# A change to a kernel

A Trainium2 kernel in raw Bass. Each change is traced through the code before it is run; then its result is given, and at the end why.

## The inputs

From the reference program:

~~~python
kernel_name = 'mk_hybrid_d1_jaxref_r4_8c7cec'
~~~

The reference program's inputs, by name, type and shape:

~~~text
L0_attn_a_x: float32 [4, 1024, 256]
L0_attn_a_Wd_q_w: float32 [256, 128]
L0_attn_a_Wd_q_b: float32 [128]
L0_attn_a_Wu_q_w: float32 [128, 256]
L0_attn_a_Wu_q_b: float32 [256]
L0_attn_a_Wq_r_w: float32 [128, 256]
L0_attn_a_Wq_r_b: float32 [256]
L0_attn_a_Wk_r_w: float32 [256, 256]
L0_attn_a_Wk_r_b: float32 [256]
L0_attn_a_Wd_kv_w: float32 [256, 128]
L0_attn_a_Wd_kv_b: float32 [128]
L0_attn_a_Wu_k_w: float32 [128, 256]
L0_attn_a_Wu_k_b: float32 [256]
L0_attn_a_Wu_v_w: float32 [128, 256]
L0_attn_a_Wu_v_b: float32 [256]
L0_attn_a_Wo_w: float32 [256, 256]
L0_attn_a_Wo_b: float32 [256]
L0_attn_b_W_x: float32 [256, 256]
L0_attn_b_W_z: float32 [256, 256]
L0_attn_b_W_params: float32 [96, 256]
L0_attn_b_conv_w: float32 [256, 1, 4]
L0_attn_b_W_dt: float32 [256, 64]
L0_attn_b_b_dt: float32 [256]
L0_attn_b_A_log: float32 [256, 16]
L0_attn_b_D_param: float32 [256]
L0_attn_b_W_out: float32 [256, 256]
L0_ffn_W_fc: float32 [1024, 256]
L0_ffn_W_proj: float32 [256, 1024]
~~~

## The kernel

This version passes the check below. Parts that the changes do not touch are left out, as marked.

~~~python
import numpy as np
from contextlib import ExitStack
import concourse.bass as bass
from concourse import mybir
F32 = mybir.dt.float32
BF16 = mybir.dt.bfloat16
I32 = mybir.dt.int32
ALU = mybir.AluOpType
ACT = mybir.ActivationFunctionType
AX_X = mybir.AxisListType.X
P = 128
B, S, D = 4, 1024, 256
T = B * S
TW = 512
NT = T // TW
TPB = S // TW
DC = D // P
# ... lines 18 to 20 left out
G = 4
NG = H // G
QT = S // P
FF = 4 * D
FC = FF // P
R = 64
NS = 16
TAPS = 4
EPS = 1e-5
SOFTMAX_SCALE = 1.0 / float(np.sqrt(np.float32(H + LAT + LAT)))
Q_PARTS = (0, 0, 1, 1, 0, 2)
K_PARTS = (0, 1, 0, 1, 2, 0)
SROWS = len(Q_PARTS) * HD
MROWS = SROWS + 3
# ... lines 35 to 61 left out
        self.nc, self.ctx = nc, ctx
    def sb(self, name, shape, dt=F32):
        return self.ctx.enter_context(self.nc.sbuf_tensor(name, shape, dt))
    def bank(self, name):
        return self.ctx.enter_context(self.nc.psum_tensor(name, [P, TW], F32))
    def sem(self, name):
        return self.ctx.enter_context(self.nc.semaphore(name))
def project(nc, io, xT, vT, split_scr, q_stack, k_stack):
    CHUNKS = 2 * DC
    with ExitStack() as ctx:
# ... lines 72 to 89 left out
        xn = m.sb("xn", [P, 2, DC, TW])
# ... lines 91 to 102 left out
        mean_ready, centred, squared = m.sem("mean_ready"), m.sem("centred"), m.sem("squared")
        var_ready, rs_guess, rs_step, normed = m.sem("var_ready"), m.sem("rs_guess"), m.sem("rs_step"), m.sem("normed")
        proj_ready, latent_kept, rotated = m.sem("proj_ready"), m.sem("latent_kept"), m.sem("rotated")
        summed, high_kept, mid_kept = m.sem("summed"), m.sem("high_kept"), m.sem("mid_kept")
# ... lines 107 to 119 left out
        UNITS = 16
# ... lines 121 to 167 left out
        def _(pe):
# ... lines 169 to 171 left out
            def turn(b, half):
                t = b * 2 + half
                pe.wait_ge(x_in[half], b * 16 + 16)
                for c in range(DC):
                    pe.wait_ge(x_kept, t * DC + c + 1)
                    for j in range(TW // P):
                        mm = nc.tensor.transpose(tr_bank[c][:, j * P:(j + 1) * P],
                                                 xin[:, half, j, c * P:(c + 1) * P], ident[:])
                    mm.then_inc(transposed, 1)
            def mean(b, half):
# ... lines 182 to 184 left out
                for c in range(DC):
                    mm = nc.tensor.matmul(mean_bank[:], mean_w[:], xT[:, c, bass.ds(t * TW, TW)],
                                          start=(c == 0), stop=(c == DC - 1))
                mm.then_inc(mean_ready, 1)
            def var(b, half):
                t = b * 2 + half
                pe.wait_ge(squared, t * DC + DC)
                pe.wait_ge(rs_step, t * 3 + 1)
                for c in range(DC):
                    mm = nc.tensor.matmul(var_bank[:], mean_w[:], sq[:, c], start=(c == 0), stop=(c == DC - 1))
                mm.then_inc(var_ready, 1)
            def project_unit(t, half, u):
# ... lines 197 to 207 left out
                bank = proj[u % 4]
                if u < 2:
                    products = [(bank[:], (wdq, wdkv)[u][:, k], xn[:, half, k]) for k in range(DC)]
                elif u >= 14:
                    for j in range(2):
                        tok = slice((2 * (u - 14) + j) * P, (2 * (u - 14) + j + 1) * P)
                        mm = nc.tensor.matmul(bank[:, j * D:(j + 1) * D], ct[:, 1, tok], wv[:], start=True, stop=True)
# ... lines 215 to 224 left out
                for k, (to, w, x) in enumerate(products):
                    mm = nc.tensor.matmul(to, w, x, start=(k == 0), stop=(k == len(products) - 1))
# ... lines 227 to 298 left out
        def _(dve):
# ... lines 300 to 325 left out
            def rotate(t, half, u):
                side, c = 1 - u % 2, u // 2
                n = t * 12 + 3 * u + 2
                bias = bcol[:, 2 + 6 * side + 3 * c:5 + 6 * side + 3 * c]
# ... lines 330 to 389 left out
def attend(nc, io, vT, split_scr, q_stack, k_stack, o_scr):
    NGT = B * NG
    UNITS = G * QT * 2
# ... lines 393 to 396 left out
    with ExitStack() as ctx:
# ... lines 398 to 410 left out
        score_bank = [m.ctx.enter_context(nc.psum_tensor(f"score_bank{i}", [P, 2, TW], F32)) for i in range(2)]
# ... lines 412 to 465 left out
        def _(pool):
# ... lines 467 to 477 left out
            def split(g, h):
# ... lines 479 to 502 left out
        def _(pe):
# ... lines 504 to 514 left out
            def scores(g, r, s, pair):
                pe.wait_ge(probs_ready, g * 2 * STEPS + 2 * s + pair + 1)
                qh, kt = s // QT, s % QT
                for j in (2 * pair, 2 * pair + 1):
                    mm = nc.tensor.matmul(score_bank[pair][:, j % 2], ks[r][0:MROWS, j, kt * P:(kt + 1) * P],
# ... lines 520 to 547 left out
            def pv(g, r, s):
# ... lines 549 to 554 left out
                for j in range(G):
                    mm = nc.tensor.matmul(o_bank[32 * j:32 * j + 32, :], vg[r][:, kt, j], probs[:, s % 2, j],
# ... lines 557 to 559 left out
            for n in range(HU):
# ... lines 561 to 563 left out
                for kh in range(2):
                    mm = nc.tensor.matmul(score_bank[n % 2][:, kh], qs[0][0:SROWS, half, j, qt * P:(qt + 1) * P],
# ... lines 566 to 575 left out
        def _(act):
            act.sem_inc(probs_ready, 2)
            def body(g, r, it, with_next):
                for s in range(STEPS):
                    act.wait_ge(pv_done, g * STEPS + (3 * STEPS + s - 1))
                    for pair in range(2):
                        act.wait_ge(scores_ready, g * 2 * STEPS + 2 * s + pair + 2)
                        nc.scalar.activation(probs[:, s % 2, 2 * pair:2 * pair + 2], score_bank[pair][:], ACT.Exp,
                                             scale=SOFTMAX_SCALE).then_inc(probs_ready, 1)
# ... lines 585 to 636 left out
class Norm:
# ... lines 638 to 643 left out
        self.set, self.mean_ready, self.centred, self.squared, self.var_ready, self.guessed, self.stepped, self.normed = (
            m.sem(n + tag) for n in ("norm_set", "mean_ready", "centred", "squared", "var_ready", "guessed",
                                     "stepped", "normed"))
# ... lines 647 to 665 left out
    def mean(self, nc, pe, t, at=None):
        pe.wait_ge(self.centred, t * DC + DC)
        for c in range(DC):
            mm = nc.tensor.matmul(self.mean_bank[:], self.mean_w[:], self.tile(c, t, at), start=(c == 0), stop=(c == DC - 1))
        mm.then_inc(self.mean_ready, 1)
    def centre(self, nc, dve, t, at=None):
# ... lines 672 to 681 left out
    def var(self, nc, pe, t):
        pe.wait_ge(self.squared, t * DC + DC)
        pe.wait_ge(self.stepped, t * 3 + 1)
        for c in range(DC):
            mm = nc.tensor.matmul(self.var_bank[:], self.mean_w[:], self.sq[:, c], start=(c == 0), stop=(c == DC - 1))
        mm.then_inc(self.var_ready, 1)
# ... lines 688 to 706 left out
def merge_heads(nc, io, xT, o_scr, recip_scr, xn, more_loads):
    with ExitStack() as ctx:
# ... lines 709 to 723 left out
        recips_ready, spread, divided, out_ready, x_new = (m.sem(n) for n in ("recips_ready", "spread", "divided", "out_ready", "mh_x_new"))
# ... lines 725 to 751 left out
        def _(pe):
            pe.wait_ge(consts_in, 48)
            pe.wait_ge(by_head_in, 16)
            def tile(b, half):
# ... lines 756 to 763 left out
                for c in range(DC):
                    pe.wait_ge(x_new, t * DC + c + 1)
                    for k in range(DC):
                        mm = nc.tensor.matmul(out_bank[c][:], wo[:, k, c * P:(c + 1) * P], o_n[:, half, k],
# ... lines 768 to 811 left out
def feed_weights(m, io, tag):
    wfc, wpr, xn = m.sb("wfc" + tag, [P, DC, FF]), m.sb("wpr" + tag, [P, FC, D]), m.sb("xn" + tag, [P, DC, T])
    return wfc, wpr, xn, [(wfc[:], io["W_fcT"].rearrange("(c p) f -> p c f", p=P)),
                          (wpr[:], io["W_projT"].rearrange("(f p) d -> p f d", p=P))]
def feed_forward(nc, io, xT, tag, given=None, out=None, xn_scan=None, more_loads=()):
    BANKS = 4
    MEAN, VAR, TURN = 2, 5, (5, 7)
    with ExitStack() as ctx:
        m = Mem(nc, ctx)
        wfc, wpr, xn, loads = given or feed_weights(m, io, tag)
# ... lines 822 to 832 left out
        y_bank = [m.bank(f"y_bank{c}" + tag) for c in range(DC)]
        turn_bank = norm.mean_bank
        more_in = m.sem("more_in" + tag)
        weights_in, hid_ready, relu_ready, hid_kept, y_ready, fired, x_new = (
            m.sem(n + tag) for n in ("weights_in", "hid_ready", "relu_ready", "hid_kept", "y_ready", "fired", "x_new"))
# ... lines 838 to 851 left out
        def _(sp):
# ... lines 853 to 859 left out
            if out is not None:
# ... lines 861 to 865 left out
                sp.wait_ge(sent, 16 * NT + 16)
# ... lines 867 to 870 left out
        def _(pe):
# ... lines 872 to 878 left out
            def project(t, f):
                pe.wait_ge(hid_kept, t * FC + f + 1 + BANKS)
                for c in range(DC):
                    if f == 0:
                        pe.wait_ge(x_new, t * DC + c + 1)
                    mm = nc.tensor.matmul(y_bank[c][:], wpr[:, f, c * P:(c + 1) * P], hid[:, f],
                                          start=(f == 0), stop=(f == FC - 1))
                    if f == FC - 1:
                        mm.then_inc(y_ready, 1)
            def turn(t, pair):
                pe.wait_ge(x_new, t * DC + 2 * DC)
                pe.wait_ge(x_kept, t * 2 + pair + 1)
                for j in range(2):
                    for c in range(DC):
                        mm = nc.tensor.transpose(turn_bank[:, (j * DC + c) * P:(j * DC + c + 1) * P],
                                                 made[:, c, (2 * pair + j) * P:(2 * pair + j + 1) * P], ident[:])
                mm.then_inc(turned, 1)
            def tile(t, with_last, with_next):
                pe.wait_ge(norm.normed, t * DC + 2 * DC)
                for f in range(FC):
                    pe.wait_ge(hid_kept, t * FC + f + 1)
                    for c in range(DC):
                        mm = nc.tensor.matmul(hid_bank[f % BANKS][:], wfc[:, c, f * P:(f + 1) * P],
                                              xn[:, c, bass.ds(t * TW, TW)], start=(c == 0), stop=(c == DC - 1))
                    mm.then_inc(hid_ready, 1)
# ... lines 904 to 911 left out
                    if f in TURN and with_last:
                        if with_next:
                            pe.wait_ge(norm.centred, t * DC + 3 * DC)
# ... lines 915 to 926 left out
        def _(act):
# ... lines 928 to 933 left out
            def keep_turned(t, pair):
                act.wait_ge(sent, t * 16 + 16)
                act.wait_ge(turned, t * 2 + pair + 1)
                nc.scalar.activation(x_out[:, 2 * pair:2 * pair + 2], turn_bank[:].rearrange("p (j d) -> p j d", j=2),
                                     ACT.Copy).then_inc(x_kept, 1)
            def tile(t, with_last, with_next):
                for f in range(FC):
                    act.wait_ge(hid_ready, t * FC + f + 1)
                    act.wait_ge(hid_kept, t * FC + f + BANKS - 1)
                    nc.scalar.activation(relu[:, f % 2], hid_bank[f % BANKS][:], ACT.Relu).then_inc(relu_ready, 1)
# ... lines 944 to 957 left out
        def _(dve):
            norm.start_dve(nc, dve)
            dve.sem_inc(hid_kept, BANKS)
            dve.sem_inc(x_new, DC)
# ... lines 962 to 964 left out
            def tile(t, with_last, with_next):
                for f in range(FC):
                    dve.wait_ge(relu_ready, t * FC + f + 1)
                    nc.vector.scalar_tensor_tensor(hid[:, f], hid_bank[f % BANKS][:], 0.0, relu[:, f % 2],
                                                   ALU.max, ALU.mult).then_inc(hid_kept, 1)
# ... lines 970 to 974 left out
                if for_scan:
                    norm.centre(nc, dve, NT + 1, 1)
                n = t * DC * LIF_STEPS
                for k in range(LIF_STEPS):
                    for c in range(DC):
                        if k == 0:
                            dve.wait_ge(y_ready, t * DC + c + 1)
                            nc.vector.tensor_scalar(count[:, c], y_bank[c][:], THETA[0], None, ALU.is_gt)\
                                .then_inc(fired, 1)
                        else:
                            dve.wait_ge(fired, n + DC * (k - 1) + c + 1)
                            nc.vector.scalar_tensor_tensor(count[:, c], y_bank[c][:], THETA[k], count[:, c],
                                                           ALU.is_gt, ALU.add).then_inc(fired, 1)
                if with_last:
                    dve.wait_ge(turned, t * 2)
                for c in range(DC):
                    dve.wait_ge(fired, n + DC * (LIF_STEPS - 1) + c + 1)
                    x = xT[:, c, bass.ds(t * TW, TW)]
                    nc.vector.scalar_tensor_tensor(x if out is None else made[:, c], count[:, c], 1.0 / LIF_STEPS, x,
                                                   ALU.mult, ALU.add).then_inc(x_new, 1)
                if for_scan:
                    norm.finish(nc, dve, NT + 1, lambda c, t: scan_tokens(c, 1))
            def scan_tokens(c, h):
                return xn_scan[:, c, TAPS - 1 + h * TW:TAPS - 1 + (h + 1) * TW]
            tiles(dve, tile)
def scan_weights(m, io):
    w = {n: m.sb(n + "_s", shape) for n, shape in (
        ("wx", [P, DC, D]), ("wz", [P, DC, D]), ("wout", [P, DC, D]), ("wpar", [P, DC, R + 2 * NS]), ("wdt", [R, D]),
        ("wtap", [P, TAPS, DC, D]), ("b_dt", [P, DC]), ("d_par", [P, DC]), ("ident", [P, P]), ("decay", [P, 6, DC, NS]))}
    loads = [(to, io[n].rearrange("(c p) n -> p c n", p=P)) for to, n in
             ((w["wx"][:], "W_xT"), (w["wz"][:], "W_zT"), (w["wout"][:], "W_outT"), (w["wpar"][:], "W_paramsT"),
              (w["decay"][:, 0], "A_log"))]
    loads += [(w["wdt"][:], io["W_dtT"]), (w["b_dt"][:], io["b_dt"]), (w["d_par"][:], io["D_param"]),
              (w["ident"][:], io["ident"])]
    loads += [(w["wtap"][:, :, c, :], io["conv"].partition_broadcast(P)) for c in range(DC)]
# ... lines 1010 to 1017 stand in the diff
            "wx", "wz", "wout", "wtap", "wpar", "wdt", "b_dt", "d_par", "ident"))
        decay = w["decay"]
        neg_a, a_col, is_small, not_small, a_den, a_rec = (decay[:, i] for i in range(6))
        d_diag = m.sb("d_diag", [P, DC, P])
        rec_diag = m.sb("rec_diag", [P, DC * NS, P])
        ones, minus_ones = m.sb("ones_s", [P, 1]), m.sb("minus_ones_s", [P, 1])
        mean_w, eps_col = m.sb("mean_w_s", [P, P]), m.sb("eps_col_s", [P, 1])
        small_any = m.sb("small_any", [P, 1])
        small_int = m.sb("small_int", [1, 1], I32)
        state = m.sb("state", [P, DC, NS])
        par = m.sb("par", [R + 2 * NS, TW])
        e_part, relu_part, log_part, one_part = (m.sb(n, [P, DC, TW]) for n in (
            "e_part", "relu_part", "log_part", "one_part"))
        dt, u, sz = (m.sb(n, [P, 2, DC, TW]) for n in ("dt", "u", "sz"))
# ... lines 1032 to 1056 stand in the diff
        def x_of(t, c):
            return xT[:, c, t * TW:(t + 1) * TW]
# ... lines 1059 to 1064 stand in the diff
                sp.wait_ge(par_kept, t + 1)
                sp.dma_start(bc_scr[t], par[R:R + 2 * NS]).then_inc(bc_out_done, 16)
            bc_out(0)
            for t in range(NT):
                sp.wait_ge(bc_out_done, 16 * (t + 1))
                for n in range(NS):
                    g = t * NS + n
# ... lines 1072 to 1078 stand in the diff
        def _(pool):
            nc.gpsimd.memset(mean_w[:], 1.0 / D).then_inc(consts_set, 1)
            nc.gpsimd.memset(eps_col[:], EPS).then_inc(consts_set, 1)
            nc.gpsimd.memset(xn[:, :, 0:TAPS - 1], 0.0).then_inc(consts_set, 1)
            nc.gpsimd.memset(ones[:], 1.0).then_inc(consts_set, 1)
            nc.gpsimd.memset(minus_ones[:], -1.0).then_inc(consts_set, 1)
            pool.wait_ge(decay_set, 6)
            nc.gpsimd.tensor_tensor(rec_diag[:], ident[:].unsqueeze(1).to_broadcast([P, DC * NS, P]),
                                    a_rec.rearrange("p f n -> p (f n)").unsqueeze(2).to_broadcast([P, DC * NS, P]),
                                    ALU.mult).then_inc(diag_set, 1)
            def make_input(g):
                t = g // NS
                pool.wait_ge(bc_in[g % BC], 16 * (g // BC) + 16)
# ... lines 1092 to 1112 stand in the diff
                for k, (to, x) in enumerate(pairs):
                    mm = nc.tensor.matmul(bank, to, x, start=(k == 0), stop=(k == len(pairs) - 1))
                mm.then_inc(done, 1)
            def mean(t):
                pe.wait_ge(soft_made, DC * t)
# ... lines 1118 to 1175 stand in the diff
                            nc.tensor.matmul(y_bank[k][:], d_diag[:, k], u[:, t % 2, k], start=False, stop=False)
# ... lines 1177 to 1226 stand in the diff
        def _(act):
            def square(t):
                k = t - TPB
                for c in range(DC):
                    act.wait_ge(centred, DC * k + c + 1)
                    if k:
                        act.wait_ge(var_ready, k)
                    nc.scalar.activation(sq[:, c], xc[:, c], ACT.Square).then_inc(squared, 1)
            def guess(t):
                k = t - TPB
                act.wait_ge(var_ready, k + 1)
                if k:
                    act.wait_ge(stepped, 3 * k)
                nc.scalar.activation(log_var[:], w1[:], ACT.Ln, bias=eps_col[:]).then_inc(guessed, 1)
                act.wait_ge(guessed, 2 * k + 1)
                nc.scalar.activation(guess_rs[:], log_var[:], ACT.Exp, scale=-0.5).then_inc(guessed, 1)
            def keep_par(t):
                act.wait_ge(par_made, t + 1)
                if t:
# ... lines 1246 to 1283 stand in the diff
                    if n == 0:
# ... lines 1285 to 1291 stand in the diff
                if t % TPB == 0:
# ... lines 1293 to 1346 stand in the diff
            keep_state(UNITS - 1)
        @block.vector
        def _(dve):
            def centre(t):
                k = t - TPB
                dve.wait_ge(mean_ready, k + 1)
                if k:
                    dve.wait_ge(squared, DC * k)
                for c in range(DC):
                    nc.vector.tensor_tensor(xc[:, c], x_of(t, c), w0[:], ALU.subtract).then_inc(centred, 1)
            def finish(t):
                k = t - TPB
                dve.wait_ge(guessed, 2 * k + 2)
                nc.vector.scalar_tensor_tensor(w1[:], w1[:], EPS, guess_rs[:], ALU.add, ALU.mult).then_inc(stepped, 1)
                dve.wait_ge(stepped, 3 * k + 1)
                nc.vector.scalar_tensor_tensor(w1[:], w1[:], -0.5, guess_rs[:], ALU.mult, ALU.mult).then_inc(stepped, 1)
                dve.wait_ge(stepped, 3 * k + 2)
                nc.vector.scalar_tensor_tensor(w1[:], w1[:], 1.5, guess_rs[:], ALU.add, ALU.mult).then_inc(stepped, 1)
                dve.wait_ge(stepped, 3 * k + 3)
                dve.wait_ge(u_made, DC * t)
# ... lines 1367 to 1382 stand in the diff
                if t:
                    dve.wait_ge(out_made, DC * t)
                for f in range(DC):
                    nc.vector.tensor_tensor(gy[:, f], y_bank[f][:], sz[:, t % 2, f], ALU.mult).then_inc(gated, 1)
            def add(t, c, bank):
                dve.wait_ge(out_made, DC * t + c + 1)
# ... lines 1389 to 1400 stand in the diff
                    nc.vector.scalar_tensor_tensor(x, a, 1.0, x, ALU.subtract, ALU.mult)
                    dve.drain()
                    nc.vector.tensor_tensor(x, x, small_part[:], ALU.add).then_inc(scaled, 1)
                else:
# ... lines 1405 to 1416 stand in the diff
                nc.vector.tensor_scalar(d_diag[:, c], ident[:], d_par[:, c:c + 1], None, ALU.mult).then_inc(taps_set, 1)
            dve.wait_ge(exp_a, 1)
            nc.vector.tensor_scalar(a_col, a_den, -1.0, None, ALU.mult).then_inc(decay_set, 1)
            dve.wait_ge(decay_set, 1)
            nc.vector.tensor_scalar(is_small, a_den, 1e-8, None, ALU.is_lt).then_inc(decay_set, 1)
            dve.wait_ge(decay_set, 2)
            nc.vector.tensor_scalar(not_small, is_small, -1.0, 1.0, ALU.mult, ALU.add).then_inc(decay_set, 1)
            dve.wait_ge(decay_set, 3)
            nc.vector.scalar_tensor_tensor(a_den, a_col, 1e-10, not_small, ALU.add, ALU.mult).then_inc(decay_set, 1)
            dve.wait_ge(decay_set, 4)
            nc.vector.tensor_tensor(a_den, a_den, is_small, ALU.add).then_inc(decay_set, 1)
            dve.wait_ge(decay_set, 5)
            nc.vector.reciprocal(a_rec, a_den).then_inc(decay_set, 1)
            nc.vector.tensor_copy(neg_a, is_small).then_inc(decay_set, 1)
# ... lines 1431 to 1439 stand in the diff
                scale(0, 0, with_small)
                for t in range(NT):
                    more, norm_more = t + 1 < NT, t + 2 < NT
# ... lines 1443 to 1466 stand in the diff
                tiles(False)
            gate(NT - 1)
            add(NT - 1, 0, w0)
            add(NT - 1, 1, w1)
def lay_out(v):
    a = {k: np.asarray(x) for k, x in v.items()}
    def pairs_swapped(w):
        return w.reshape(*w.shape[:-1], D // 2, 2)[..., ::-1].reshape(w.shape)
    def cols(w):
        return w.reshape(DC, P).T
    at, mb = (lambda n: a["L0_attn_a_" + n]), (lambda n: a["L0_attn_b_" + n])
    q = [cols(x) for x in (at("Wq_r_b"), pairs_swapped(at("Wq_r_b")), at("Wu_q_b"))]
    k = [cols(x) for x in (at("Wk_r_b"), pairs_swapped(at("Wk_r_b")), at("Wu_k_b"))]
    bcol = np.stack([at("Wd_q_b"), at("Wd_kv_b")] + [x[:, c] for side in (q, k) for c in range(DC) for x in side], 1)
    theta = np.float32(10000.0) ** (np.float32(-2.0) * np.arange(D // 2, dtype=np.float32)) / np.float32(D // 2)
    angle = np.arange(S, dtype=np.float32)[:, None] * theta.astype(np.float32)[None, :]
    cos, sin = np.cos(angle), np.sin(angle)
    out = {
        "x": at("x"), "ident": np.eye(P, dtype=np.float32),
        "cos": np.repeat(cos.T, 2, axis=0), "sin": np.stack([-sin.T, sin.T], 1).reshape(D, S),
        "Wd_q": at("Wd_q_w"), "Wd_kv": at("Wd_kv_w"), "Wu_q": at("Wu_q_w"), "Wq_r": at("Wq_r_w"),
        "Wq_r_swap": pairs_swapped(at("Wq_r_w")), "Wu_k": at("Wu_k_w"), "Wk_r": at("Wk_r_w"),
        "Wk_r_swap": pairs_swapped(at("Wk_r_w")), "Wu_v": at("Wu_v_w"),
        "bv": np.broadcast_to(at("Wu_v_b"), (P, D)), "bcol_attn": bcol,
        "Wo": at("Wo_w"), "bo": cols(at("Wo_b")),
# ... lines 1492 to 1494 left out
        "W_outT": mb("W_out").T, "conv": mb("conv_w").reshape(D, TAPS).T, "b_dt": cols(mb("b_dt")),
# ... lines 1496 to 1498 left out
def program(nc, io, out):
# ... lines 1500 to 1502 left out
    bc_scr = nc.dram_tensor("bc_scr", (NT, 2 * NS, TW), F32, kind="Internal").ap()
    with ExitStack() as ctx:
        xT = ctx.enter_context(nc.sbuf_tensor("xT", [P, DC, T], F32))
        with ExitStack() as first:
            vT = first.enter_context(nc.sbuf_tensor("vT", [P, B * NG, QT, G * HD], F32))
# ... lines 1508 to 1521 left out
def kernel(**inputs):
# ... lines 1523 to 1526 left out
    io = {name[3:-5]: nc.dram_tensor(name, a.shape, mybir.dt.from_np(a.dtype), kind="ExternalInput").ap()
# ... lines 1528 to 1531 left out
~~~

## The check

Each version is built for the chip and then run in the instruction-level simulator with its race detector on. The run must end, and the outputs must be finite and agree with the reference within bounds. A version can fail by a data race, a semaphore race, a deadlock, NaN or inf, wrong values, a read of memory that it has not written, or a refusal by the build. The simulator fills memory that was never written with NaN and refuses most reads of bytes that still belong to an earlier tile. The race detector takes semaphore waits and drains, with what follows from them, as order. Queue order serves between TensorE's matmuls and transposes, except in the row-tile case below; on another engine it does not order a compute instruction's write after an earlier compute instruction's read, whatever the distance. It also counts as data races, when nothing orders them, two engines on one PSUM bank and 32-partition quadrant, reads included; two matmuls from different row tiles of one tiling mode into one bank and quadrant; and two Pool instructions in which different Q7 cores both read or both write the same 16 partitions, the cores being counted from each operand's start partition. A wait on an engine's compute instruction covers its earlier compute instructions. Most reads of SBUF or PSUM bytes last written under another tensor's name are refused, padding included.

## Change 1, to the kernel above

~~~diff
--- before.py
+++ after.py
@@ -1010,8 +1010,12 @@
     return w, loads
 def scan(nc, io, xT, xn, w, bc_scr):
     RING = 6
+    OUTS = 5
+    AHEAD = 3
+    LAG = 3
     BC = 6
     D_UNIT = 8
+    ON_DVE = (3, 5)
     with ExitStack() as ctx:
         m = Mem(nc, ctx)
         wx, wz, wout, wtap, wpar, wdt, b_dt, d_par, ident = (w[n] for n in (
@@ -1032,25 +1036,27 @@
         gy = m.sb("gy", [P, DC, TW])
         bc = m.sb("bc", [P, BC, 2, TW])
         ring = m.sb("ring", [P, RING, DC, TW])
+        outs = m.sb("outs", [P, OUTS, DC, TW])
         small_part = m.sb("small_part", [P, TW])
         xc, sq = m.sb("xc_s", [P, DC, TW]), m.sb("sq_s", [P, DC, TW])
         log_var, guess_rs = m.sb("log_var", [P, TW]), m.sb("guess_rs", [P, TW])
-        a_bank = [[m.bank(f"a_bank{i}{f}") for f in range(DC)] for i in range(2)]
+        a_bank = [m.ctx.enter_context(nc.psum_tensor(f"a_bank{i}", [P, DC, TW], F32)) for i in range(2)]
         y_bank = [m.bank(f"ys_bank{f}") for f in range(DC)]
         w0, w1 = m.bank("work0"), m.bank("work1")
         (exp_a, decay_set, small_summed, consts_set, taps_set, diag_set, bc_out_done) = (m.sem(n + "_s") for n in (
             "exp_a", "decay_set", "small_summed", "consts_set", "taps_set", "diag_set", "bc_out_done"))
         (mean_ready, centred, squared, var_ready, guessed, stepped, normed) = (m.sem(n + "_s") for n in (
             "mean_ready", "centred", "squared", "var_ready", "guessed", "stepped", "normed"))
-        (par_made, par_kept, u_made, u_kept, dt_made, split, soft_made, soft_step, z_made, z_kept) = (
+        (par_made, par_kept, u_made, u_kept, dt_made, split, soft_made, soft_step, z_made, z_kept, one_made, less_one) = (
             m.sem(n + "_s") for n in ("par_made", "par_kept", "u_made", "u_kept", "dt_made", "split", "soft_made",
-                                      "soft_step", "z_made", "z_kept"))
-        (decays, inputs, scaled, scanned, state_kept, weighted, summed, gated, out_made, x_new) = (
-            m.sem(n + "_s") for n in ("decays", "inputs", "scaled", "scanned", "state_kept", "weighted", "summed",
-                                      "gated", "out_made", "x_new"))
+                                      "soft_step", "z_made", "z_kept", "one_made", "less_one"))
+        (decays, inputs, scaled, scanned, state_kept, weighted, dve_weighted, summed, gated, out_made, x_new) = (
+            m.sem(n + "_s") for n in ("decays", "inputs", "scaled", "scanned", "state_kept", "weighted", "dve_weighted",
+                                      "summed", "gated", "out_made", "x_new"))
         bc_in = [m.sem(f"bc_in{i}") for i in range(BC)]
         block = ctx.enter_context(nc.Block())
         UNITS = NT * NS
+        SPLIT = 8
         def at(t, start=0):
             first = TAPS - 1 + t % TPB * TW - start
             return slice(first, first + TW)
@@ -1059,6 +1065,11 @@
         def states_before(g):
             t, n = g // NS, g % NS
             return (t + 1) // TPB * NS + (n if t % TPB == 0 else 0)
+        def on_dve(g):
+            return g % NS in ON_DVE
+        def weighted_by(g):
+            mine = on_dve(g)
+            return (dve_weighted if mine else weighted), sum(on_dve(k) == mine for k in range(g + 1))
         @block.sync
         def _(sp):
             def bc_out(t):
@@ -1072,7 +1083,7 @@
                     if n == 12 and t + 1 < NT:
                         bc_out(t + 1)
                     if g >= BC:
-                        sp.wait_ge(weighted, g - BC + 1)
+                        sp.wait_ge(*weighted_by(g - BC))
                     sp.dma_start(bc[:, g % BC], bc_scr[t].rearrange("(g n) t -> n g t", n=NS)[n].partition_broadcast(P))\
                         .then_inc(bc_in[g % BC], 16)
         @block.gpsimd
@@ -1092,21 +1103,24 @@
                 if g % NS == 0:
                     pool.wait_ge(u_kept, DC * t + DC)
                 if g >= RING:
-                    pool.wait_ge(summed, g - RING + 1)
+                    pool.wait_ge(*weighted_by(g - RING))
+                    if (g - RING) // NS % TPB == 0:
+                        pool.wait_ge(state_kept, states_before(g - RING) + 1)
                 nc.gpsimd.tensor_tensor(ring[:, g % RING], u[:, t % 2], bc[:, g % BC, 0:1].to_broadcast([P, DC, TW]),
                                         ALU.mult).then_inc(inputs, 1)
             def weigh(g):
                 pool.wait_ge(scanned, DC * g + DC)
-                if g // NS % TPB == 0:
-                    pool.wait_ge(state_kept, states_before(g) + 1)
-                nc.gpsimd.tensor_tensor(ring[:, g % RING], ring[:, g % RING],
+                if g >= OUTS:
+                    pool.wait_ge(summed, g - OUTS + 1)
+                nc.gpsimd.tensor_tensor(outs[:, g % OUTS], ring[:, g % RING],
                                         bc[:, g % BC, 1:2].to_broadcast([P, DC, TW]), ALU.mult).then_inc(weighted, 1)
-            make_input(0)
-            make_input(1)
+            for g in range(AHEAD):
+                make_input(g)
             for g in range(UNITS):
-                if g + 2 < UNITS:
-                    make_input(g + 2)
-                weigh(g)
+                if g + AHEAD < UNITS:
+                    make_input(g + AHEAD)
+                if not on_dve(g):
+                    weigh(g)
         @block.tensor
         def _(pe):
             def product(bank, pairs, done):
@@ -1118,58 +1132,36 @@
                 product(w0[:], [(mean_w[:], x_of(t, c)) for c in range(DC)], mean_ready)
             def var(t):
                 pe.wait_ge(squared, DC * (t - TPB) + DC)
-                if t > TPB:
-                    pe.wait_ge(x_new, DC * (t - 2))
-                else:
-                    pe.wait_ge(z_kept, DC * t)
+                pe.wait_ge(z_kept, DC * t)
                 product(w1[:], [(mean_w[:], sq[:, c]) for c in range(DC)], var_ready)
             def parameters(t):
                 if t >= TPB:
                     pe.wait_ge(normed, DC * (t - TPB) + DC)
+                    pe.wait_ge(x_new, DC * (t - TPB))
                 elif t > 0:
                     pe.wait_ge(soft_made, DC * t)
                 product(w0[0:R + 2 * NS], [(wpar[:, c], xn[:, c, at(t)]) for c in range(DC)], par_made)
-            def u_taps(t, f, taps):
-                if taps[0] == 0:
-                    if f == 1:
-                        pe.wait_ge(u_kept, DC * t + 1)
-                    elif 0 < t < TPB:
-                        pe.wait_ge(z_kept, DC * t)
+            def u_taps(t, f, taps, bank):
                 for tap in taps:
                     for c in range(DC):
-                        mm = nc.tensor.matmul(w1[:], wtap[:, tap, c, f * P:(f + 1) * P], xn[:, c, at(t, TAPS - 1 - tap)],
+                        mm = nc.tensor.matmul(bank, wtap[:, tap, c, f * P:(f + 1) * P], xn[:, c, at(t, TAPS - 1 - tap)],
                                               start=(tap == 0 and c == 0), stop=(tap == TAPS - 1 and c == DC - 1))
                 if taps[-1] == TAPS - 1:
                     mm.then_inc(u_made, 1)
-            def step_size(t, f):
-                if f == 0:
-                    pe.wait_ge(par_kept, t + 1)
-                else:
-                    pe.wait_ge(soft_made, DC * t + 1)
-                product(w0[:], [(wdt[:, f * P:(f + 1) * P], par[0:R])], dt_made)
-            def z_half(t, f):
-                if f == 0:
-                    pe.wait_ge(u_kept, DC * t + DC)
-                else:
-                    pe.wait_ge(z_kept, DC * t + 1)
-                product(w1[:], [(wz[:, c, f * P:(f + 1) * P], xn[:, c, at(t)]) for c in range(DC)], z_made)
+            def step_size(t, f, bank):
+                product(bank, [(wdt[:, f * P:(f + 1) * P], par[0:R])], dt_made)
+            def z_half(t, f, bank):
+                product(bank, [(wz[:, c, f * P:(f + 1) * P], xn[:, c, at(t)]) for c in range(DC)], z_made)
             def out(t, c, bank):
                 pe.wait_ge(gated, DC * t + DC)
-                if c == 1:
-                    if bank is w1:
-                        pe.wait_ge(x_new, DC * t + 1)
-                elif t + 2 < NT:
-                    pe.wait_ge(z_kept, DC * (t + 2) + DC)
-                else:
-                    pe.wait_ge(x_new, DC * t)
                 product(bank[:], [(wout[:, f, c * P:(c + 1) * P], gy[:, f]) for f in range(DC)], out_made)
             def unit_sum(g):
                 t, n = g // NS, g % NS
                 if n == 0:
                     pe.wait_ge(gated, DC * t)
-                pe.wait_ge(weighted, g + 1)
+                pe.wait_ge(*weighted_by(g))
                 for f in range(DC):
-                    mm = nc.tensor.matmul(y_bank[f][:], rec_diag[:, f * NS + n], ring[:, g % RING, f],
+                    mm = nc.tensor.matmul(y_bank[f][:], rec_diag[:, f * NS + n], outs[:, g % OUTS, f],
                                           start=(n == 0), stop=(n == NS - 1))
                     if n == D_UNIT and f == 0:
                         for k in range(DC):
@@ -1177,50 +1169,71 @@
                 mm.then_inc(summed, 1)
             pe.wait_ge(consts_set, 5)
             parameters(0)
+            pe.wait_ge(par_kept, 1)
+            step_size(0, 0, a_bank[0][:, 0])
+            step_size(0, 1, a_bank[0][:, 1])
             pe.wait_ge(taps_set, TAPS + DC)
-            u_taps(0, 0, range(TAPS))
-            step_size(0, 0)
-            u_taps(0, 1, range(TAPS))
-            step_size(0, 1)
+            u_taps(0, 0, range(TAPS), y_bank[0][:])
+            u_taps(0, 1, range(TAPS), y_bank[1][:])
             pe.wait_ge(decay_set, 8)
-            nc.tensor.matmul(y_bank[0][0:1, 0:1], small_any[:], ones[:], start=True, stop=True).then_inc(small_summed, 1)
-            z_half(0, 0)
-            z_half(0, 1)
+            nc.tensor.matmul(w1[0:1, 0:1], small_any[:], ones[:], start=True, stop=True).then_inc(small_summed, 1)
+            z_half(0, 0, a_bank[1][:, 0])
+            z_half(0, 1, a_bank[1][:, 1])
             pe.wait_ge(diag_set, 1)
             pe.wait_ge(decay_set, 9)
+            pe.wait_ge(u_kept, DC)
             for t in range(NT):
                 more, norm_more = t + 1 < NT, t + 2 < NT
                 for n in range(NS):
-                    if t * NS + n >= 2:
-                        unit_sum(t * NS + n - 2)
+                    if t * NS + n >= LAG:
+                        unit_sum(t * NS + n - LAG)
+                    if n == 0:
+                        if t >= TPB:
+                            pe.wait_ge(x_new, DC * (t - 2) + 1)
+                            out(t - 2, 1, w0)
+                        if more and t + 1 >= TPB:
+                            var(t + 1)
                     if more:
-                        if n == 1:
+                        if n == 2:
                             parameters(t + 1)
-                            u_taps(t + 1, 0, (0, 1))
-                        if n == 2:
-                            u_taps(t + 1, 0, (2, 3))
+                            if t + 1 < TPB:
+                                pe.wait_ge(z_kept, DC * (t + 1))
+                            u_taps(t + 1, 0, (0, 1), w1[:])
                         if n == 3:
-                            step_size(t + 1, 0)
+                            u_taps(t + 1, 0, (2, 3), w1[:])
                         if n == 4:
-                            u_taps(t + 1, 1, (0, 1))
+                            pe.wait_ge(par_kept, t + 2)
+                            step_size(t + 1, 0, w0[:])
                         if n == 5:
-                            u_taps(t + 1, 1, (2, 3))
-                        if n == 8:
-                            step_size(t + 1, 1)
-                        if n == 9:
-                            z_half(t + 1, 0)
-                        if n == 11:
-                            z_half(t + 1, 1)
-                    if t and n == 12:
-                        out(t - 1, 0, w1)
-                    if norm_more and n == 13:
+                            pe.wait_ge(u_kept, DC * (t + 1) + 1)
+                            u_taps(t + 1, 1, (0, 1), w1[:])
+                        if n == 6:
+                            pe.wait_ge(split, SPLIT * (t + 1) + 2)
+                            step_size(t + 1, 1, w0[:])
+                            u_taps(t + 1, 1, (2, 3), w1[:])
+                        if n == 10:
+                            pe.wait_ge(u_kept, DC * (t + 1) + DC)
+                            z_half(t + 1, 0, w1[:])
+                        if n == 13:
+                            pe.wait_ge(z_kept, DC * (t + 1) + 1)
+                            z_half(t + 1, 1, w1[:])
+                    if norm_more and n == 12:
                         mean(t + 2)
-                    if t and n == 14:
+                    if t and more and n == 14:
+                        if norm_more:
+                            pe.wait_ge(centred, DC * t + DC)
+                        else:
+                            pe.wait_ge(soft_made, DC * (t + 2))
+                        out(t - 1, 0, w0)
+                    if not more and n == 5:
+                        pe.wait_ge(x_new, DC * (t - 1))
+                        out(t - 1, 0, w0)
+                    if not more and n == 6:
+                        pe.wait_ge(z_kept, DC * (t + 1))
                         out(t - 1, 1, w1)
-                    if norm_more and n == 15:
-                        var(t + 2)
-            unit_sum(UNITS - 2)
-            unit_sum(UNITS - 1)
+            for g in range(UNITS - LAG, UNITS):
+                unit_sum(g)
+            pe.wait_ge(x_new, DC * (NT - 1))
             out(NT - 1, 0, w0)
             out(NT - 1, 1, w1)
         @block.scalar
@@ -1246,38 +1259,38 @@
                     act.wait_ge(bc_out_done, 16 * t)
                     act.wait_ge(dt_made, DC * t)
                 nc.scalar.activation(par[:], w0[0:R + 2 * NS], ACT.Copy).then_inc(par_kept, 1)
-            def silu_u(t, f):
+            def silu_u(t, f, bank):
                 act.wait_ge(u_made, DC * t + f + 1)
                 if t >= 2:
                     act.wait_ge(summed, (t - 1) * NS)
-                nc.scalar.activation(u[:, t % 2, f], w1[:], ACT.Silu).then_inc(u_kept, 1)
-                nc.scalar.preload_act_table_set("natural_log_exp_and_others")
-            def silu_z(t, f):
+                nc.scalar.activation(u[:, t % 2, f], bank, ACT.Silu).then_inc(u_kept, 1)
+            def silu_z(t, f, bank):
                 act.wait_ge(z_made, DC * t + f + 1)
                 if t >= 2:
                     act.wait_ge(gated, DC * (t - 1))
-                nc.scalar.activation(sz[:, t % 2, f], w1[:], ACT.Silu).then_inc(z_kept, 1)
+                nc.scalar.activation(sz[:, t % 2, f], bank, ACT.Silu).then_inc(z_kept, 1)
+            def exp_tables():
                 nc.scalar.preload_act_table_set("natural_log_exp_and_others")
-            def soft_exp(t, f):
+            def soft_split(t, f, bank):
                 act.wait_ge(dt_made, DC * t + f + 1)
                 if t:
-                    act.wait_ge(soft_made, DC * (t - 1) + f + 1)
-                i = (DC * t + f) * 6
-                nc.scalar.activation(e_part[:, f], w0[:], ACT.Abs, bias=b_dt[:, f:f + 1]).then_inc(split, 1)
-                nc.scalar.activation(relu_part[:, f], w0[:], ACT.Relu, bias=b_dt[:, f:f + 1]).then_inc(split, 1)
-                act.wait_ge(split, i + 1)
+                    act.wait_ge(soft_made, DC * t)
+                nc.scalar.activation(e_part[:, f], bank, ACT.Abs, bias=b_dt[:, f:f + 1]).then_inc(split, 1)
+                nc.scalar.activation(relu_part[:, f], bank, ACT.Relu, bias=b_dt[:, f:f + 1]).then_inc(split, 1)
+            def soft_exp(t, f):
+                act.wait_ge(split, SPLIT * t + 2 * f + 1)
                 nc.scalar.activation(e_part[:, f], e_part[:, f], ACT.Exp, scale=-1.0).then_inc(split, 1)
-            def soft_log(t, f):
-                i = (DC * t + f) * 6
-                act.wait_ge(split, i + 3)
+            def soft_log(t):
                 nc.scalar.preload_act_table_set("natural_log")
-                nc.scalar.activation(log_part[:, f], e_part[:, f], ACT.Ln, bias=ones[:]).then_inc(split, 1)
-                nc.scalar.preload_act_table_set("natural_log_exp_and_others")
-            def soft_rest(t, f):
-                i = (DC * t + f) * 6
-                nc.scalar.activation(one_part[:, f], e_part[:, f], ACT.Identity, bias=ones[:]).then_inc(split, 1)
-                act.wait_ge(split, i + 5)
-                nc.scalar.activation(w0[:], one_part[:, f], ACT.Identity, bias=minus_ones[:]).then_inc(split, 1)
+                for f in range(DC):
+                    act.wait_ge(split, SPLIT * t + 5 + f)
+                    nc.scalar.activation(log_part[:, f], e_part[:, f], ACT.Ln, bias=ones[:]).then_inc(split, 1)
+            def soft_one(t, f):
+                nc.scalar.activation(one_part[:, f], e_part[:, f], ACT.Identity, bias=ones[:]).then_inc(one_made, 1)
+            def soft_less_one(t, f, bank):
+                act.wait_ge(one_made, DC * t + f + 1)
+                act.wait_ge(split, SPLIT * t + 4)
+                nc.scalar.activation(bank, one_part[:, f], ACT.Identity, bias=minus_ones[:]).then_inc(less_one, 1)
             def make_decay(g):
                 t, n = g // NS, g % NS
                 for f in range(DC):
@@ -1285,7 +1298,9 @@
                         act.wait_ge(soft_made, DC * t + f + 1)
                     if g >= 2:
                         act.wait_ge(scanned, DC * (g - 2) + f + 1)
-                    nc.scalar.activation(a_bank[g % 2][f][:], dt[:, t % 2, f], ACT.Exp, scale=a_col[:, f, n:n + 1])\
+                        if on_dve(g - 2):
+                            act.wait_ge(*weighted_by(g - 2))
+                    nc.scalar.activation(a_bank[g % 2][:, f], dt[:, t % 2, f], ACT.Exp, scale=a_col[:, f, n:n + 1])\
                         .then_inc(decays, 1)
             def keep_state(g):
                 t, n = g // NS, g % NS
@@ -1293,54 +1308,69 @@
                     act.wait_ge(scanned, DC * g + DC)
                     if t >= TPB:
                         act.wait_ge(scanned, DC * (g - NS) + DC)
-                    nc.scalar.activation(state[:, :, n], ring[:, g % RING, :, TW - 1], ACT.Copy).then_inc(state_kept, 1)
+                    h = a_bank[g % 2] if on_dve(g) else ring[:, g % RING]
+                    nc.scalar.activation(state[:, :, n], h[:, :, TW - 1], ACT.Copy).then_inc(state_kept, 1)
             nc.scalar.activation(a_den, neg_a, ACT.Exp).then_inc(exp_a, 1)
             nc.scalar.preload_act_table_set("natural_log_exp_and_others")
             act.wait_ge(consts_set, 5)
             keep_par(0)
-            silu_u(0, 0)
-            soft_exp(0, 0)
-            soft_log(0, 0)
-            soft_rest(0, 0)
-            silu_u(0, 1)
-            soft_exp(0, 1)
-            soft_log(0, 1)
-            soft_rest(0, 1)
+            for f in range(DC):
+                soft_split(0, f, a_bank[0][:, f])
+            for f in range(DC):
+                soft_exp(0, f)
+            soft_log(0)
+            for f in range(DC):
+                soft_one(0, f)
+                soft_less_one(0, f, a_bank[0][:, f])
+            for f in range(DC):
+                silu_u(0, f, y_bank[f][:])
+            for f in range(DC):
+                silu_z(0, f, a_bank[1][:, f])
+            exp_tables()
+            act.wait_ge(z_kept, DC)
             act.wait_ge(decay_set, 1)
             for t in range(NT):
                 more, norm_more = t + 1 < NT, t + 2 < NT
                 for n in range(NS):
                     g = t * NS + n
+                    if g >= 2 and on_dve(g - 2):
+                        keep_state(g - 2)
                     make_decay(g)
-                    if g >= 2:
+                    if g >= 2 and not on_dve(g - 2):
                         keep_state(g - 2)
-                    if t == 0 and n < DC:
-                        silu_z(0, n)
                     if t and more and n == 0:
                         guess(t + 1)
                     if more:
-                        if n == 2:
+                        if n == 3:
                             keep_par(t + 1)
                         if n == 4:
-                            silu_u(t + 1, 0)
+                            silu_u(t + 1, 0, w1[:])
+                            exp_tables()
                         if n == 5:
+                            soft_split(t + 1, 0, w0[:])
+                        if n == 6:
+                            soft_split(t + 1, 1, w0[:])
                             soft_exp(t + 1, 0)
-                        if n == 6:
-                            soft_log(t + 1, 0)
+                            soft_exp(t + 1, 1)
                         if n == 7:
-                            soft_rest(t + 1, 0)
+                            soft_log(t + 1)
+                            exp_tables()
                         if n == 8:
-                            silu_u(t + 1, 1)
+                            soft_one(t + 1, 0)
+                            soft_less_one(t + 1, 0, w0[:])
+                            soft_one(t + 1, 1)
                         if n == 9:
-                            silu_z(t + 1, 0)
+                            silu_u(t + 1, 1, w1[:])
+                            exp_tables()
                         if n == 10:
-                            soft_exp(t + 1, 1)
-                        if n == 11:
-                            soft_log(t + 1, 1)
+                            act.wait_ge(soft_made, DC * (t + 1) + 1)
+                            soft_less_one(t + 1, 1, w0[:])
                         if n == 12:
-                            soft_rest(t + 1, 1)
-                        if n == 13:
-                            silu_z(t + 1, 1)
+                            silu_z(t + 1, 0, w1[:])
+                            exp_tables()
+                        if n == 14:
+                            silu_z(t + 1, 1, w1[:])
+                            exp_tables()
                     if norm_more and n == 15:
                         square(t + 2)
             keep_state(UNITS - 2)
@@ -1367,16 +1397,17 @@
                 dve.wait_ge(z_made, DC * t)
                 for c in range(DC):
                     nc.vector.tensor_tensor(xn[:, c, at(t)], xc[:, c], w1[:], ALU.mult).then_inc(normed, 1)
-            def soft(t, f):
+            def soft(t, f, bank):
                 i = DC * t + f
-                dve.wait_ge(split, 6 * i + 6)
-                nc.vector.tensor_tensor(w0[:], e_part[:, f], w0[:], ALU.subtract).then_inc(soft_step, 1)
+                dve.wait_ge(less_one, i + 1)
+                nc.vector.tensor_tensor(bank, e_part[:, f], bank, ALU.subtract).then_inc(soft_step, 1)
+                dve.wait_ge(split, SPLIT * t + 7 + f)
                 dve.wait_ge(soft_step, 2 * i + 1)
-                nc.vector.tensor_tensor(w0[:], w0[:], log_part[:, f], ALU.add).then_inc(soft_step, 1)
+                nc.vector.tensor_tensor(bank, bank, log_part[:, f], ALU.add).then_inc(soft_step, 1)
                 dve.wait_ge(soft_step, 2 * i + 2)
                 if t >= 2:
                     dve.wait_ge(decays, DC * NS * (t - 1))
-                nc.vector.tensor_tensor(dt[:, t % 2, f], w0[:], relu_part[:, f], ALU.add).then_inc(soft_made, 1)
+                nc.vector.tensor_tensor(dt[:, t % 2, f], bank, relu_part[:, f], ALU.add).then_inc(soft_made, 1)
             def gate(t):
                 dve.wait_ge(summed, NS * t + NS)
                 dve.wait_ge(z_kept, DC * t + DC)
@@ -1389,12 +1420,10 @@
                 nc.vector.tensor_tensor(x_of(t, c), bank[:], x_of(t, c), ALU.add).then_inc(x_new, 1)
             def scale(g, f, with_small):
                 t, n = g // NS, g % NS
-                x, a = ring[:, g % RING, f], a_bank[g % 2][f][:]
+                x, a = ring[:, g % RING, f], a_bank[g % 2][:, f]
                 dve.wait_ge(decays, DC * g + f + 1)
                 dve.wait_ge(inputs, g + 1)
                 if with_small:
-                    if DC * g + f:
-                        dve.wait_ge(scaled, DC * g + f)
                     nc.vector.scalar_tensor_tensor(small_part[:], dt[:, t % 2, f], is_small[:, f, n:n + 1], x,
                                                    ALU.mult, ALU.mult)
                     dve.drain()
@@ -1405,12 +1434,18 @@
                     nc.vector.scalar_tensor_tensor(x, a, 1.0, x, ALU.subtract, ALU.mult).then_inc(scaled, 1)
             def run(g, f):
                 t, n = g // NS, g % NS
-                x, a = ring[:, g % RING, f], a_bank[g % 2][f][:]
+                x, a = ring[:, g % RING, f], a_bank[g % 2][:, f]
                 dve.wait_ge(scaled, DC * g + f + 1)
                 if t % TPB:
                     dve.wait_ge(state_kept, states_before(g - NS) + 1)
-                nc.vector.tensor_tensor_scan(x, a, x, state[:, f, n:n + 1] if t % TPB else 0.0, ALU.mult, ALU.add)\
+                nc.vector.tensor_tensor_scan(a if on_dve(g) else x, a, x, state[:, f, n:n + 1] if t % TPB else 0.0, ALU.mult, ALU.add)\
                     .then_inc(scanned, 1)
+            def weigh(g):
+                dve.wait_ge(scanned, DC * g + DC)
+                if g >= OUTS:
+                    dve.wait_ge(summed, g - OUTS + 1)
+                nc.vector.tensor_tensor(outs[:, g % OUTS], a_bank[g % 2][:], bc[:, g % BC, 1:2].to_broadcast([P, DC, TW]),
+                                        ALU.mult).then_inc(dve_weighted, 1)
             for tap in range(TAPS):
                 nc.vector.tensor_tensor(wtap[:, tap], wtap[:, tap], wx[:], ALU.mult).then_inc(taps_set, 1)
             for c in range(DC):
@@ -1431,9 +1466,9 @@
             dve.wait_ge(decay_set, 7)
             nc.vector.tensor_reduce(small_any[:], neg_a.rearrange("p c n -> p (c n)"), AX_X, ALU.add).then_inc(decay_set, 1)
             for f in range(DC):
-                soft(0, f)
+                soft(0, f, a_bank[0][:, f])
             dve.wait_ge(small_summed, 1)
-            nc.vector.tensor_copy(small_int[:], y_bank[0][0:1, 0:1]).then_inc(decay_set, 1)
+            nc.vector.tensor_copy(small_int[:], w1[0:1, 0:1]).then_inc(decay_set, 1)
             dve.wait_ge(decay_set, 9)
             small = dve.value_load(small_int[:])
             def tiles(with_small):
@@ -1443,24 +1478,30 @@
                     for n in range(NS):
                         g = t * NS + n
                         scale(g, 1, with_small)
+                        if g and on_dve(g - 1):
+                            weigh(g - 1)
                         run(g, 0)
                         if g + 1 < UNITS:
                             scale(g + 1, 0, with_small)
                         run(g, 1)
                         if t and n == 1:
                             gate(t - 1)
-                        if more and n == 6:
-                            soft(t + 1, 0)
-                        if more and n == 11:
-                            soft(t + 1, 1)
-                        if t and n == 12:
-                            add(t - 1, 0, w1)
-                        if norm_more and n == 13:
+                        if more and n == 7:
+                            soft(t + 1, 0, w0[:])
+                        if more and n == 9:
+                            soft(t + 1, 1, w0[:])
+                        if norm_more and n == 11:
                             centre(t + 2)
-                        if t and n == 14:
-                            add(t - 1, 1, w1)
+                        if t and more and n == 13:
+                            add(t - 1, 0, w0)
+                        if t and more and n == 15:
+                            add(t - 1, 1, w0)
                         if norm_more and n == 15:
                             finish(t + 2)
+                        if not more and n == 5:
+                            add(t - 1, 0, w0)
+                        if not more and n == 6:
+                            add(t - 1, 1, w1)
             with dve.If(small != 0):
                 tiles(True)
             with dve.Else():
~~~

### Trace

1. The hunks in order.
 - Constants: `OUTS = 5`, `AHEAD = 3`, `LAG = 3`, `ON_DVE = (3, 5)`.
 - Allocations: new `outs`; `a_bank` becomes two [P, DC, TW] PSUM tensors; semaphores `one_made`, `less_one`, `dve_weighted`; `SPLIT = 8`.
 - Helpers `on_dve` and `weighted_by`; SP's `bc` reuse wait goes through `weighted_by`.
 - Pool: `make_input` waits on `weighted_by(g - RING)` and, for even tiles, `state_kept`; `weigh` writes `outs` and skips n = 3, 5.
 - PE: startup products move to `a_bank`, `y_bank`, `w1`; waits move into the loop; `out` is rescheduled over `w0`/`w1`; `unit_sum` lags by 3 and reads `outs`.
 - ACT: softplus is split up; `make_decay` waits on `dve_weighted` for units scanned into PSUM; `keep_state` reads `a_bank` for those units and goes before `make_decay`.
 - DVE: `soft` takes a bank; `scale` loses its `scaled` wait; `run` may write `a`; `weigh` is new; the tile schedule moves.

2. Space. `outs` adds 5*2*512*4 = 20480 bytes per partition; the whole total cannot be formed from the printed lines. PSUM: `a_bank` 2 x 2 banks, `y_bank` 2, `w0` and `w1` 2, which makes 8 and fits. Operands: DVE's `weigh` has one PSUM input and one SBUF input; the scan into `a` takes `a` from PSUM and `x` from SBUF. Pool touches only `ring`, `bc` and `outs`, all SBUF.

3. Startup. `step_size(0, f)` fills `a_bank[0][:, f]`, and ACT and DVE work on it there. `make_decay(0)` overwrites it after `soft_made` reaches f + 1, the last DVE read of that bank. `silu_z(0, f)` reads `a_bank[1]`; `make_decay(1)` overwrites that on ACT itself, and the new `act.wait_ge(z_kept, DC)` orders write after read. `y_bank` is released by `pe.wait_ge(u_kept, DC)`. `w1[0:1, 0:1]` is read by DVE's copy, which gives the ninth `decay_set`, awaited by PE before `u_taps(1, ...)`. Startup closes.

4. Softplus in `w0`. Per tile `split` rises by abs0, relu0, abs1, relu1, exp0, exp1, log0, log1: 8, equal to `SPLIT`. For tile 1, PE overwrites `w0` at n = 6 after `split` 10, so both f = 0 reads are done. ACT writes `w0` at n = 8 after `split` 12. The f = 1 write at n = 10 waits for `soft_made` 3. DVE reads logs after `split` 15 and 16. `one_part` of the next tile is written only after `soft_made` of this one, which follows `less_one`. All ordered.

5. Could the new schedule of `w0` deadlock? With TPB = 2 and NT = 8, at t = 1: `mean(3)` at n = 12 needs `soft_made` 6; `out(0, 0, w0)` at n = 14 needs `centred` 4, which `centre(3)` gives. DVE's `add(0, 1, w0)` at t = 1, n = 15 needs `out_made` 2, from PE at t = 2, n = 0 after `unit_sum(29)`; scans through 31 are already issued, so PE gets there, and `x_new` 1 is up. `var(3)` then feeds `guess(3)`, and `finish(3)` ends. `parameters(3)` waits for `normed` 4 and `x_new` 2. Last tile: `out(5, 1, w0)`, then `out(6, 0, w0)` after `x_new` 12, `out(6, 1, w1)` after `z_kept` 16, and the final pair after `x_new` 14. No cycle appears.

6. Rings. `make_input(9)` overwrites `ring[3]`, last used by unit 3: it waits for `dve_weighted` 1 and `state_kept` 4. For unit 4 it waits on `weighted` 4 (units 0, 1, 2, 4), which matches the count in `weighted_by`. `outs` slot g % 5 is reused after `summed` g - 4, on both Pool and DVE. `bc` slot reuse waits on the engine that reads it last.

7. Now `a_bank` for units scanned in place. ACT's loop at t = 0, n = 5, g = 5: `if g >= 2 and on_dve(g - 2): keep_state(g - 2)` runs `keep_state(3)`, since 3 is in `ON_DVE`. It waits for `scanned` 8 and reads `h = a_bank[g % 2]`, that is `a_bank[1][:, :, 511]`, incrementing `state_kept`. The next ACT instruction is `make_decay(5)`, whose `activation(a_bank[g % 2][:, f], ...)` writes all 512 columns of the same `a_bank[1][:, f]`. Question: does any wait put that write after the read?

8. `make_decay(5)` waits, for f = 0, `scanned` 7 and `*weighted_by(3)`, which is `dve_weighted` 1; `soft_made` is for the first unit of a tile. `scanned` comes from DVE's `run(3, f)`, before the read. `dve_weighted` 1 comes from DVE's `weigh(3)`, which waits for `scanned` 8 and, at g = 3 below OUTS, nothing else. In tile 0 `run` has no `state_kept` wait, since `t % TPB` is 0. Nothing leading to `dve_weighted` 1 passes through `state_kept` 4. No ACT instruction stands between with a self-wait. Pool's `make_input(9)` does wait for that `state_kept`, but `make_decay(5)` does not depend on it.

9. That leaves only ACT's queue order between a read and a later write of the same PSUM bytes. The Trainium skill's PSUM page calls the ScalarE queue strict FIFO, which concerns issue; the check states that off TensorE queue order does not order a write after an earlier read. Step 3's `z_kept` wait guards precisely such a pair. The overlap is column 511 of both banks. It recurs for `keep_state(5)` with `make_decay(7)`, and in each even tile. The earlier code read the state from `ring`, written by other engines, so it had no such pair.

10. Another place: `scale` with `with_small` lost `dve.wait_ge(scaled, DC * g + f)`. `scale(g + 1, 0)` writes `small_part` after `run(g, 0)`, which has waited for `scaled` 2g + 1 only, while `scale(g, 1)` read it under 2g + 2. That too is a write after a read ordered only by the queue, but it lies in the branch for `small != 0`, and the printed lines do not give `A_log`.

11. Weighing. The `a_bank` pair runs on every schedule, early in tile 0, whatever the inputs. The `small_part` pair is conditional. Deadlock, space and counts gave nothing. The forecast is a data race on `a_bank[1]` between ACT's state copy of unit 3 and its decay write of unit 5.

Verdict before the run: it fails with a data race (chance of passing: 10 in 100).

### Result

The version failed with a data race.

~~~text
PsumBankConflict: PSUM bank conflict (core 0): Activation READ(a_bank1) and the earlier DVE READ(a_bank1) both use PSUM bank 2, partitions 0-31, and nothing orders them: the earlier instruction is DVE instruction #1669 and engine Activation is only synchronized with DVE instructions through #1667.
Prior Instruction I-12398 : DVE TensorTensor wait:S[scanned_s]>=8 out=[dt.float32@outs_set+3072:[[5120, 128], [1, 1024]]] in=[dt.float32@a_bank1_set:[[1024, 128], [1, 1024]], dt.float32@bc_set+3584:[[6144, 128], [0, 2], [1, 512]]] op=AluOpType.mult  update:S[dve_weighted_s]++1
Current Instruction I-8478 : ACT Activation wait:S[scanned_s]>=8 out=[dt.float32@state_set+3:[[32, 128], [16, 2]]] in=[dt.float32@a_bank1_set+511:[[1024, 128], [512, 2]], 0, 1, 0] func=ActivationFunctionType.Copy  update:S[state_kept_s]++1
~~~

## Trying a fix

The message pairs two reads of `a_bank1`: DVE's TensorTensor I-12398 is `weigh(3)`, ACT's Copy I-8478 is `keep_state(3)` (`state_set+3`, column 511). Both wait only for `scanned` 8, so ACT is synchronized with DVE through #1667, not with the weighing, #1669. Selecting `a_bank` for `h` in `keep_state` set it off; two engines' reads on one bank and quadrant conflict. Steps 7 to 9 found a different pair there: that copy against `make_decay(5)`. A repair must order copy against weighing and the decay write after both. Waiting in `keep_state` on `weighted_by(g)` adds no dependency on ACT's later work, since `make_decay(g + 2)` already needs it; a `state_kept` wait then covers the write. Step 10's `small_part` overwrite needs its dropped `scaled` wait back.

~~~diff
--- before.py
+++ after.py
@@ -1301,4 +1301,6 @@
                         if on_dve(g - 2):
                             act.wait_ge(*weighted_by(g - 2))
+                            if (g - 2) // NS % TPB == 0:
+                                act.wait_ge(state_kept, states_before(g - 2) + 1)
                     nc.scalar.activation(a_bank[g % 2][:, f], dt[:, t % 2, f], ACT.Exp, scale=a_col[:, f, n:n + 1])\
                         .then_inc(decays, 1)
@@ -1309,4 +1311,6 @@
                     if t >= TPB:
                         act.wait_ge(scanned, DC * (g - NS) + DC)
+                    if on_dve(g):
+                        act.wait_ge(*weighted_by(g))
                     h = a_bank[g % 2] if on_dve(g) else ring[:, g % RING]
                     nc.scalar.activation(state[:, :, n], h[:, :, TW - 1], ACT.Copy).then_inc(state_kept, 1)
@@ -1425,4 +1429,6 @@
                 dve.wait_ge(inputs, g + 1)
                 if with_small:
+                    if DC * g + f:
+                        dve.wait_ge(scaled, DC * g + f)
                     nc.vector.scalar_tensor_tensor(small_part[:], dt[:, t % 2, f], is_small[:, f, n:n + 1], x,
                                                    ALU.mult, ALU.mult)
~~~

For unit 3 the order becomes `scanned` 8, `dve_weighted` 1, the state copy, `state_kept` 4, then the decay write of unit 5. `weigh(3)` runs in DVE's unit 4 and needs only decays of unit 4, already issued, so no cycle forms. Odd tiles copy no state and get no count that fails to arrive. The `scaled` wait names an earlier DVE increment. The remaining risk is another bank or ordering fault later in the new schedule, though a walk through it found none. Chance of passing: 84 in 100.

The patched version passed the check.

The patched version passes, though it was not run on a chip. The patch cures the fault. It gives up the overlap of ACT's state copy with DVE's weighing. The `state_kept` wait and the restored `scaled` wait were not tested alone, and no printed line shows that the `small != 0` branch ran. The forecast's "needs only decays of unit 4" is too narrow: `scale(4, 1)`, ahead of `weigh(3)`, also waits for `inputs` 5, from Pool.

## Why change 1 failed

The rule comes from the check and the Trainium skill's PSUM page: two engines whose accesses to one bank and 32-partition quadrant nothing orders conflict, reads included. Before the change `keep_state` read the state from `ring` in SBUF, where no bank is involved, and Pool weighed from there too.

The skill's page reports overlapping ScalarE and VectorE reads raising `PSUM_COLLISION` and mostly returning wrong data, so results on a chip can be wrong when the two overlap; how often they overlap here was not measured.

The trace in hindsight. The verdict was right, by the wrong pair. Step 7 found the right reader, `keep_state(3)` on `a_bank[1]`. Step 8 set `weigh(3)` beside it, both on `scanned` 8, yet never compared the two reads. Step 2's "Pool touches only `ring`, `bc` and `outs`" is false: `make_input` also reads `u`, which is in SBUF too, so the conclusion that Pool stays out of PSUM stands.

Step 11's forecast names another pair than the reported one: "between ACT's state copy of unit 3 and its decay write of unit 5".

The ACT write-after-read of steps 7 to 9 is not shown by either run. The patched version closes it with `act.wait_ge(state_kept, states_before(g - 2) + 1)`, which is 4 for unit 3. Neither run reported step 10's `small_part` pair; the patched version restores the `scaled` wait, so it lacks that fault.

To carry over. When a result moves from SBUF into a PSUM bank, list every engine that now touches that bank, readers included, and check that waits, or what follows from them, order each pair of accesses by different engines to one bank and 32-partition quadrant; two readers there on different engines, released by the same wait and with nothing else to order them, are a bank conflict.
